# A change to a kernel

A Trainium2 kernel in Tile. Each change is traced through the code before it is run; then its result is given, and at the end why.

## The inputs

The reference program's inputs, by name, type and shape:

~~~text
x: float32 [3125, 256]
src: int32 [53125]
dst: int32 [53125]
edge_type_16: int32 [53125]
edge_weight: float32 [53125]
L0_gnn_thetas: float32 [3, 256, 256]
L0_gnn_phis: float32 [3, 256, 256]
L0_gnn_gammas: float32 [3, 256]
L0_gnn_betas: float32 [3, 256]
L1_gnn_basis1: float32 [8, 256, 256]
L1_gnn_att1: float32 [16, 8]
L1_gnn_root1: float32 [256, 256]
L1_gnn_bias1: float32 [256]
L1_gnn_ln1_g: float32 [256]
L1_gnn_ln1_b: float32 [256]
L1_gnn_basis2: float32 [8, 256, 256]
L1_gnn_att2: float32 [16, 8]
L1_gnn_root2: float32 [256, 256]
L1_gnn_bias2: float32 [256]
L1_gnn_ln2_g: float32 [256]
L1_gnn_ln2_b: float32 [256]
L2_gnn_W: float32 [256, 256]
L2_gnn_b: float32 [256]
L3_gnn_Wqkv: float32 [256, 768]
L3_gnn_bqkv: float32 [768]
L3_gnn_ln_attn_g: float32 [256]
L3_gnn_ln_attn_b: float32 [256]
L3_gnn_ln_res_g: float32 [256]
L3_gnn_ln_res_b: float32 [256]
L3_gnn_W_in: float32 [256, 1024]
L3_gnn_b_in: float32 [1024]
L3_gnn_W_out: float32 [1024, 256]
L3_gnn_b_out: float32 [256]
~~~

## The kernel

This version passes the check below. Parts that the changes do not touch are left out, as marked.

~~~python
from contextlib import ExitStack
import numpy as np
import concourse.bass as bass
import concourse.tile as tile
from concourse import mybir
from concourse._compat import with_exitstack
F32 = mybir.dt.float32
BF = mybir.dt.bfloat16
I32 = mybir.dt.int32
AF = mybir.ActivationFunctionType
OP = mybir.AluOpType
AX = mybir.AxisListType
PSUM = bass.MemoryType.PSUM
DRAM = bass.MemoryType.DRAM
N = 3125
E = 53125
D = 256
T = 25
KS = [42, 24, 22, 21, 20, 20, 19, 18, 18, 17, 17, 17, 16, 16, 15, 15, 14, 14, 14, 13, 13, 12, 11, 10, 9]
NRS = [128] * 24 + [53]
SO = [sum(KS[:j]) for j in range(T)]
S = sum(KS)
EP, EC = 125, 425
PADF = 48
EPS = 1e-5
KP = [k + 1 for k in KS]
def windows(kp, nr):
    nch = -(-nr * kp // 128)
    win = []
    for c in range(nch):
        n0 = 128 * c // kp
        n1 = min((128 * c + 127) // kp, nr - 1)
        win.append((n0, n1))
    return win
WIN = [windows(KP[j], NRS[j]) for j in range(T)]
NCH = [len(w) for w in WIN]
WID = [max(b - a + 1 for a, b in w) for w in WIN]
CO = [sum(NCH[:j]) for j in range(T)]
SC = sum(NCH)
# ... lines 40 to 44 left out
MTOT = _o
def emask_np():
    m = np.zeros((128, MTOT), np.float32)
    for j in range(T):
        kp, o, w = KP[j], MOFF[(KP[j], NRS[j])], WID[j]
        for c, (n0, n1) in enumerate(WIN[j]):
            for e in range(128):
                n = (128 * c + e) // kp
                if n <= n1:
                    m[e, o + c * w + n - n0] = 1.0
    return m
def extra():
    return {"emask": emask_np()}
ORD3 = [22, 0] + list(range(1, 22)) + [23, 24]
def bc(t, free, off=0, parts=None):
    a = t if isinstance(t, bass.AP) else t[:]
    p = list(a.ap[0])
    if parts is not None:
        p = [p[0], parts]
    return bass.AP(tensor=a.tensor, offset=a.offset + off, ap=[p] + [list(f) for f in free])
class Kern:
    def __init__(self, tc, ins, out, stop=None):
        self.tc, self.nc, self.i, self.out, self.stop = tc, tc.nc, ins, out, stop
        self.done = False
    def gather(self, out, table, idx, axis=0):
        self.nc.gpsimd.indirect_dma_start(
            out=out, out_offset=None, in_=table,
            in_offset=bass.IndirectOffsetOnAxis(ap=idx, axis=axis))
    def run(self):
        with ExitStack() as ctx:
            self.top(ctx)
    def top(self, ctx):
        tc, nc = self.tc, self.nc
        self.cst = ctx.enter_context(tc.tile_pool(name="cst", bufs=1))
        self.dr = ctx.enter_context(tc.tile_pool(name="dr", bufs=1, space=DRAM))
        self.constants()
        self.pos = self.cst.tile([128, S], I32, name="pos_nm")
        self.mask = self.cst.tile([128, S], F32, name="mask_nm")
        self.nperm = self.cst.tile([128, T], I32, name="nperm")
        self.nf = self.cst.tile([128, T], F32, name="nf")
        self.key = self.cst.tile([128, T], F32, name="keyp")
        self.flg = self.cst.tile([128, 2 * T + 5], F32, name="flg")
        nc.vector.memset(self.flg, 0.0)
        self.idxb = self.cst.tile([128, T], I32, name="idxb")
        self.etab = self.dr.tile([(2 * PADF + E) * 3], F32, name="etab")
        self.tabs = [self.dr.tile([T * 128, 257 if l == 0 else 256], F32, name=f"ptab{l}") for l in range(3)]
        self.x1t = self.dr.tile([T * 128, 256], F32, name="x1t")
        self.h1t = self.dr.tile([T * 128, 256], F32, name="h1t")
        self.yt = self.dr.tile([T * 128, 256], F32, name="yt")
        self.qvt = self.dr.tile([T * 128, 512], F32, name="qvt")
        self.kt = self.dr.tile([T * 128, 256], F32, name="kt")
        self.fl = [self.dr.tile([3, 128 * KP[j]], F32, name=f"fl{j}") for j in range(T)]
        self.xpc = ExitStack()
        xpp = self.xpc.enter_context(tc.tile_pool(name="xpp", bufs=1, side="right"))
        self.xp = [xpp.tile([128, D], F32, name=f"xp{j}") for j in range(T)]
        with ExitStack() as c0:
            self.xT = c0.enter_context(tc.tile_pool(name="xTp", bufs=1, side="right")).tile([128, 2, T * 128], F32, name="xT")
            with ExitStack() as c1:
# ... lines 103 to 105 left out
                ep = c0.enter_context(tc.tile_pool(name="em", bufs=1, side="right"))
                self.coef = ep.tile([128, SC, 16], F32, name="coef")
                self.emi = ep.tile([128, SC], I32, name="emi")
# ... lines 109 to 123 left out
        bad = self.cst.tile([1, 1], I32, name="bad")
        with tc.tile_pool(name="fin", bufs=1) as fp, tc.tile_pool(name="finp", bufs=1, space=PSUM) as fpp:
            fs = fp.tile([128, 1], F32, name="fs")
            nc.vector.tensor_reduce(fs, self.flg, AX.X, OP.add)
            ps = fpp.tile([1, 1], F32, name="fps")
# ... lines 129 to 134 left out
    def dump(self, tiles, key):
        if self.stop != key:
            return False
        for j in range(T):
            nr = NRS[j]
            self.scatter(tiles[j][:nr], j)
        self.done = True
        return True
    def scatter(self, src, j):
        nr = NRS[j]
        self.nc.gpsimd.indirect_dma_start(
            out=self.out, out_offset=bass.IndirectOffsetOnAxis(ap=self.nperm[:nr, j:j + 1], axis=0),
            in_=src, in_offset=None)
    def constants(self):
        nc, cst = self.nc, self.cst
        it = cst.tile([128, 128], I32, name="it_pf")
        nc.gpsimd.iota(it, pattern=[[1, 128]], base=0, channel_multiplier=-1)
        self.ident = cst.tile([128, 128], F32, name="ident")
        nc.vector.tensor_scalar(self.ident, it, 0.0, None, OP.is_equal)
        self.uincl = cst.tile([128, 128], F32, name="uincl")
        nc.vector.tensor_scalar(self.uincl, it, 0.0, None, OP.is_ge)
        self.ustr = cst.tile([128, 128], F32, name="ustr")
        nc.vector.tensor_scalar(self.ustr, it, 0.0, None, OP.is_gt)
        self.ltstr = cst.tile([64, 64], F32, name="ltstr")
        nc.vector.tensor_scalar(self.ltstr, it[:64, :64], 0.0, None, OP.is_lt)
        self.sh64 = cst.tile([64, 128], F32, name="sh64")
        nc.vector.tensor_scalar(self.sh64, it[:64, :], 64.0, None, OP.is_equal)
        self.ones = cst.tile([128, 128], F32, name="ones")
        nc.vector.memset(self.ones, 1.0)
        self.ioc = cst.tile([128, 128], F32, name="ioc")
        nc.gpsimd.iota(self.ioc, pattern=[[1, 128]], base=0, channel_multiplier=0,
                       allow_small_or_imprecise_dtypes=True)
        self.iocb = cst.tile([128, 128], BF, name="iocb")
        nc.vector.tensor_copy(self.iocb, self.ioc)
        self.iop = cst.tile([128, 1], F32, name="iop")
        nc.gpsimd.iota(self.iop, pattern=[[0, 1]], base=0, channel_multiplier=1,
                       allow_small_or_imprecise_dtypes=True)
        self.kcb = cst.tile([128, T], F32, name="kcb")
        for j in range(T):
            nc.vector.memset(self.kcb[:, j:j + 1], float((PADF - KS[j] - 1) * 3))
        self.real = cst.tile([128, T], F32, name="real")
        nc.vector.memset(self.real, 1.0)
        nc.vector.tensor_scalar(self.real[:, T - 1:T], self.iop, 53.0, None, OP.is_lt)
    def wL0(self, ctx):
        nc, tc = self.nc, self.tc
        wp = ctx.enter_context(tc.tile_pool(name="w0", bufs=1))
        self.w0 = [wp.tile([128, 2, 512], F32, name=f"w0_{l}") for l in range(3)]
        self.gam = wp.tile([128, 3, 2], F32, name="gam")
        self.bet = wp.tile([128, 3, 2], F32, name="bet")
# ... lines 184 to 186 left out
        with tc.tile_pool(name="w0l", bufs=2) as lp, tc.tile_pool(name="w0p", bufs=2, space=PSUM) as pp:
            for l in range(3):
                th = lp.tile([128, 2, 256], F32, name="th")
                ph = lp.tile([128, 2, 256], F32, name="ph")
# ... lines 191 to 193 left out
                for s, w in enumerate((th, ph)):
                    ps = pp.tile([128, 2, 256], F32, name="wps")
# ... lines 196 to 199 left out
    def pre(self, ctx):
        nc, tc = self.nc, self.tc
        p = ctx.enter_context(tc.tile_pool(name="pre", bufs=1))
        pp = ctx.enter_context(tc.tile_pool(name="prep", bufs=2, space=PSUM))
        p2 = ctx.enter_context(tc.tile_pool(name="prep2", bufs=2, space=PSUM))
        dsti = p.tile([EP, EC + 1], I32, name="dsti")
        nc.vector.memset(dsti[:, EC:EC + 1], -1)
        nc.sync.dma_start(dsti[:, :EC], self.i["dst"].rearrange("(p c) -> p c", p=EP))
        raw = p.tile([EP, 3, EC], I32, name="raw")
# ... lines 209 to 212 left out
        for c in range(T):
            nc.scalar.dma_start(self.xp[c][:NRS[c]], xi[c * 128:c * 128 + NRS[c]])
        lo_i = p.tile([EP, EC + 1], I32, name="lo_i")
        lob = p.tile([EP, EC + 1], BF, name="lob")
        hib = p.tile([EP, EC + 1], BF, name="hib")
# ... lines 218 to 222 left out
        hp = hctx.enter_context(tc.tile_pool(name="hist", bufs=1))
        ohl = hp.tile([EP, 64, EC + 1], BF, name="ohl")
        ohh = hp.tile([EP, 49, EC + 1], BF, name="ohh")
# ... lines 226 to 229 left out
        tabi = p.tile([EP, EC, 3], F32, name="tabi")
# ... lines 231 to 233 left out
        zt = p.tile([1, PADF * 3], F32, name="zt")
# ... lines 235 to 239 left out
        for c in range(T):
            nr = NRS[c]
            tp = p2.tile([128, 2, 128], F32, name="tp")
            for k in range(2):
                nc.tensor.transpose(tp[:, k, :nr], self.xp[c][:nr, k * 128:(k + 1) * 128], self.ident[:nr, :nr])
            nc.scalar.copy(xTo[:, :, c * 128:c * 128 + nr], tp[:, :, :nr])
        cps = pp.tile([64, 49], F32, name="cps", tag="sm")
        for c in range(EC):
            nc.tensor.matmul(cps, ohl[:, :, c], ohh[:, :, c], start=(c == 0), stop=(c == EC - 1))
        c64 = p.tile([64, 49], F32, name="c64")
        nc.vector.tensor_copy(c64, cps)
        hctx.close()
        pl = ctx.enter_context(tc.tile_pool(name="prel", bufs=1))
        pt = pl.tile([128, T, 257], F32, name="pt")
        for c in range(T):
            nr = NRS[c]
            pq = p2.tile([128, 256], F32, name="pq")
            for k in range(2):
                nc.tensor.matmul(pq[:nr], xTo[:, k, c * 128:c * 128 + nr], self.w0[0][:, k, :256], start=(k == 0), stop=(k == 1))
            nc.scalar.copy(pt[:nr, c, :256], pq[:nr])
        cp = pp.tile([128, T], F32, name="cp", tag="sm")
        nc.tensor.matmul(cp, self.ident[:64, :], bc(c64, [[2, 25]]), start=True, stop=False)
        nc.tensor.matmul(cp[:, :24], self.sh64, bc(c64, [[2, 24]], off=1), start=False, stop=True)
        cnt = p.tile([128, T], F32, name="cnt")
        nc.vector.tensor_copy(cnt, cp)
        cum = p.tile([128, T], F32, name="cum")
# ... lines 266 to 268 left out
        ep = pp.tile([128, T], F32, name="ep", tag="sm")
        nc.tensor.matmul(ep, self.uincl, cnt, start=True, stop=False)
        nc.tensor.matmul(ep, self.ones, cum, start=False, stop=True)
        epi = p.tile([128, T], I32, name="epi")
        nc.vector.tensor_copy(epi, ep)
        pay = p.tile([128, T, 5], BF, name="pay")
        e0 = p.tile([128, T], I32, name="e0")
# ... lines 276 to 281 left out
        kb = p.tile([128, T], F32, name="kb")
# ... lines 283 to 285 left out
        oh = pl.tile([128, T, 64], BF, name="ohk")
        nc.vector.tensor_tensor(oh, bc(pay, [[5, T], [0, 64]], off=2), bc(self.iocb, [[0, T], [1, 64]]), OP.is_equal)
        ce = p.tile([128, T + 1, 64], BF, name="ce")
# ... lines 289 to 291 left out
        rr = p.tile([128, 64], F32, name="rr")
        nc.vector.tensor_copy(rr, ce[:, T])
        tk = pp.tile([64, 1], F32, name="tk", tag="sm")
        nc.tensor.matmul(tk, rr, self.ones[:, 0:1], start=True, stop=True)
        tb = p.tile([64, 128], F32, name="tb")
        nc.vector.tensor_copy(tb, bc(tk, [[0, 128]]))
        bp = pp.tile([128, 64], F32, name="bp", tag="sm")
        nc.tensor.matmul(bp, self.ustr, rr, start=True, stop=False)
        nc.tensor.matmul(bp, tb, self.ltstr, start=False, stop=True)
        b_s = p.tile([128, 64], F32, name="b_s")
        nc.vector.tensor_copy(b_s, bp)
        w = p.tile([128, T, 64], F32, name="w")
        nc.vector.tensor_tensor(w, ce[:, :T], bc(b_s, [[0, T], [1, 64]]), OP.add)
        nc.vector.tensor_tensor(w, w, oh, OP.mult)
        posf = p.tile([128, T], F32, name="posf")
        nc.vector.tensor_reduce(posf, w, AX.X, OP.add)
        nc.vector.tensor_copy(pt[:, :, 256], posf)
        posi = p.tile([128, T], I32, name="posi")
        nc.vector.tensor_copy(posi, posf)
        pli = p.tile([128, T], I32, name="pli")
        plo = p.tile([128, T], F32, name="plo")
        phb = p.tile([128, T], BF, name="phb")
        nc.vector.tensor_scalar(pli, posi, 127, None, OP.bitwise_and)
        nc.vector.tensor_copy(plo, pli)
        phi_ = p.tile([128, T], I32, name="phi")
        nc.vector.tensor_scalar(phi_, posi, 7, None, OP.arith_shift_right)
        nc.vector.tensor_copy(phb, phi_)
        ohj = p.tile([128, T, T], BF, name="ohj")
        nc.vector.tensor_tensor(ohj, bc(phb, [[1, T], [0, T]]), bc(self.iocb, [[0, T], [1, T]]), OP.is_equal)
        mvp = p.tile([128, T, 5, T], BF, name="mvp")
        nc.vector.tensor_tensor(mvp, bc(ohj, [[T, T], [0, 5], [1, T]]), bc(pay, [[5, T], [1, 5], [0, T]]), OP.mult)
        ohr = p.tile([128, T, 128], BF, name="ohr")
        ip = pp.tile([128, 5, T], F32, name="ip", tag="sm")
# ... lines 325 to 327 left out
        ip_s = p.tile([128, 5, T], F32, name="ip_s")
        nc.vector.tensor_copy(ip_s, ip)
        ef = p.tile([128, T], F32, name="ef")
# ... lines 331 to 339 left out
    def spawn(self, gen):
        self.pend.append(gen)
    def tick(self, n=1):
        for _ in range(n):
            for g in list(self.pend):
                try:
                    next(g)
                except StopIteration:
                    self.pend.remove(g)
    def drain(self):
        while self.pend:
            self.tick()
    def L0(self, ctx):
        nc, tc = self.nc, self.tc
        bp = ctx.enter_context(tc.tile_pool(name="l0b", bufs=3))
        gp = ctx.enter_context(tc.tile_pool(name="l0g", bufs=9))
        wk = ctx.enter_context(tc.tile_pool(name="l0w", bufs=2))
        st = ctx.enter_context(tc.tile_pool(name="l0s", bufs=1))
        pq_ = ctx.enter_context(tc.tile_pool(name="l0pq", bufs=2, space=PSUM))
        tp_ = ctx.enter_context(tc.tile_pool(name="l0tp", bufs=2, space=PSUM))
        pp_ = ctx.enter_context(tc.tile_pool(name="l0pp", bufs=3, space=PSUM))
        ep = ctx.enter_context(tc.tile_pool(name="emp", bufs=2))
        eps_ = ctx.enter_context(tc.tile_pool(name="emps", bufs=1, space=PSUM))
        self.pend = []
        blks, sels, fls = {}, {}, {}
        att = st.tile([16, 16], F32, name="att")
        nc.scalar.dma_start(att[:, :8], self.i["L1_gnn_att1"])
        nc.scalar.dma_start(att[:, 8:], self.i["L1_gnn_att2"])
        is15 = st.tile([16, 1], F32, name="is15")
        nc.vector.tensor_scalar(is15, self.iop[:16], 15.0, None, OP.is_equal)
        def checks():
            f = self.flg
            kc = st.tile([128, T], F32, name="kc")
            nc.vector.scalar_tensor_tensor(kc, self.key, 3.0, self.kcb, OP.mult, OP.add)
            nc.vector.tensor_scalar(f[:, T:2 * T], kc, float(3 * PADF), None, OP.is_gt)
            with tc.tile_pool(name="chk", bufs=1) as cp:
                sd = cp.tile([EP, 3, EC], I32, name="c_sd")
# ... lines 377 to 381 left out
                t = cp.tile([EP, EC], F32, name="c_t")
                nc.vector.tensor_tensor(t, sd[:, 2], sd[:, 1], OP.is_lt)
                nc.vector.tensor_reduce(f[:EP, 2 * T:2 * T + 1], t, AX.X, OP.add)
                a = cp.tile([EP, 2, EC], I32, name="c_a")
                q = cp.tile([EP, 2, EC], I32, name="c_q")
                g = cp.tile([EP, 2, EC], I32, name="c_g")
                w = cp.tile([EP, 2, EC], F32, name="c_w")
                v = t
                r = cp.tile([EP, 4], F32, name="c_r")
                ri = cp.tile([EP, 2, 4], I32, name="c_ri")
                rf = cp.tile([EP, 8], F32, name="c_rf")
# ... lines 393 to 408 left out
                ps = tp_.tile([128, 2, 128], F32, name="tp")
# ... lines 410 to 413 left out
        def fetch(j):
            K, nr = KS[j], NRS[j]
            blk = bp.tile([128, KS[0] + 1, 3], F32, name="blk")
            tot = (2 * PADF + E) * 3
# ... lines 418 to 422 left out
            d = bp.tile([128, KS[0]], F32, name="dsel")
            sel = bp.tile([128, KS[0]], I32, name="sel")
# ... lines 425 to 427 left out
        def fetch2(j):
            K, nr, blk = KS[j], NRS[j], blks[j]
            nc.vector.tensor_tensor(self.flg[:nr, j:j + 1], blk[:nr, K:K + 1, 0], self.nf[:nr, j:j + 1], OP.not_equal)
            fl = bp.tile([128, 3, KP[0]], F32, name="fl")
            if nr < 128:
                nc.vector.memset(fl, 0.0)
            nc.vector.tensor_scalar(fl[:nr, 0, K:K + 1], self.iop[:nr], float(128 * j), None, OP.add)
            nc.vector.tensor_copy(fl[:nr, 1, :K + 1], blk[:nr, :K + 1, 1])
            nc.vector.tensor_tensor(fl[:nr, 2, :K], blk[:nr, :K, 2], self.mask[:nr, SO[j]:SO[j] + K], OP.mult)
            nc.vector.tensor_copy(fl[:nr, 2, K:K + 1], blk[:nr, K:K + 1, 2])
            fls[j] = fl
        def fetch_x(j):
            nr = NRS[j]
            self.gather(self.xp[j][:nr], self.i["x"], self.nperm[:nr, j:j + 1])
            yield
            yield
            tp = tp_.tile([128, 2, 128], F32, name="tp")
            for k in range(2):
                nc.tensor.transpose(tp[:, k, :nr], self.xp[j][:nr, k * 128:(k + 1) * 128], self.ident[:nr, :nr])
            yield
            nc.scalar.copy(self.xT[:, :, j * 128:j * 128 + nr], tp[:, :, :nr])
        def emprep(j):
            kp, nch, nr = KP[j], NCH[j], NRS[j]
            fl = self.fl[j]
            ema = ep.tile([KP[0], 128], F32, name="ema")
# ... lines 453 to 455 left out
            ps = eps_.tile([128, 512], F32, name="emps")
# ... lines 457 to 459 left out
            for c0 in range(0, nch, 8):
                g = min(8, nch - c0)
                et = ep.tile([16, 1024], F32, name="et16")
                ew = ep.tile([16, 1024], F32, name="ew16")
# ... lines 464 to 472 left out
                ps = eps_.tile([128, 512], F32, name="emps")
# ... lines 474 to 476 left out
        def epil(l, j, acc, stat):
            K, nr = KS[j], NRS[j]
            pq = pq_.tile([128, 512], F32, name="pq")
            for k in range(2):
# ... lines 481 to 487 left out
            tp = tp_.tile([128, 2, 128], F32, name="tp")
# ... lines 489 to 494 left out
        def x1gen(j):
            nr = NRS[j]
            tp = tp_.tile([128, 2, 128], F32, name="tp")
            for k in range(2):
                nc.tensor.transpose(tp[:nr, k, :], self.xT[:, k, j * 128:j * 128 + nr], self.ident)
            yield
            u = wk.tile([128, 256], F32, name="ptl", bufs=4)
            nc.vector.tensor_tensor(u[:nr], tp[:nr].rearrange("p a b -> p (a b)"), self.xp[j][:nr], OP.add)
            yield from self.ln(wk, u[:nr], self.xp[j][:nr], nr)
            nc.sync.dma_start(self.x1t[j * 128:j * 128 + nr], self.xp[j][:nr])
            yield
            yield from self.tr(tp_, self.xp[j], self.xT[:, :, j * 128:j * 128 + nr], nr)
        for l in range(3):
            stat = st.tile([128, 2, T, 6], F32, name=f"stat{l}")
            rl = 257 if l == 0 else 256
            if l == 0:
                fetch(0)
                fetch(1)
            for j in range(T):
                K, nr = KS[j], NRS[j]
                if l == 0:
                    if j + 2 < T:
# ... lines 517 to 521 left out
                acc = wk.tile([128, 4, 256], F32, name="acc", bufs=3)
                prev = None
                for ci, k0 in enumerate(range(0, K, 4)):
                    g = min(4, K - k0)
                    t = gp.tile([128, 4, 257], F32, name="g")
# ... lines 527 to 547 left out
            mv = st.tile([128, 2, 2], F32, name=f"mv{l}")
            for k in range(2):
                nc.vector.bn_aggr(mv[:, k], stat[:, k].rearrange("p a b -> p (a b)"))
            sc = st.tile([128, 2, 2], F32, name=f"sc{l}")
            ve = st.tile([128, 2], F32, name=f"ve{l}")
# ... lines 553 to 558 left out
            for c0 in range(0, N, 512):
# ... lines 560 to 562 left out
                for j in range(c0 // 128, (c1 + 127) // 128):
                    nr = NRS[j]
                    if l < 2:
                        pq = pp_.tile([128, 256], F32, name="pp")
                        for k in range(2):
                            nc.tensor.matmul(pq[:nr], self.xT[:, k, j * 128:j * 128 + nr], self.w0[l + 1][:, k, :256], start=(k == 0), stop=(k == 1))
                        ptl = wk.tile([128, 256], F32, name="ptl", bufs=4)
# ... lines 570 to 576 left out
    def ln(self, pool, u, out, nr):
        nc = self.nc
        st = pool.tile([128, 6], F32, name="ln_st", bufs=4)
        mv = pool.tile([128, 2], F32, name="ln_mv", bufs=4)
        rs = pool.tile([128, 1], F32, name="ln_rs", bufs=4)
        nc.vector.bn_stats(st[:nr], u)
        nc.vector.bn_aggr(mv[:nr], st[:nr])
        nc.vector.tensor_scalar(rs[:nr], mv[:nr, 1:2], EPS, None, OP.add)
        nc.scalar.activation(rs[:nr], rs[:nr], AF.Sqrt)
        yield
        nc.vector.reciprocal(rs[:nr], rs[:nr])
        nc.vector.tensor_scalar(out, u, mv[:nr, 0:1], rs[:nr], OP.subtract, OP.mult)
    def tr(self, psp, src, dst, nr, name="tp"):
        nc = self.nc
        tp = psp.tile([128, 2, 128], F32, name=name)
        for k in range(2):
            nc.tensor.transpose(tp[:, k, :nr], src[:nr, k * 128:(k + 1) * 128], self.ident[:nr, :nr])
        yield
        nc.scalar.copy(dst, tp[:, :, :nr])
    def lnf(self, *a):
        for _ in self.ln(*a):
            pass
    def bcl(self, pool, name, ap):
        t = pool.tile([128, ap.shape[0]], F32, name=name)
        self.nc.scalar.dma_start(t, ap.partition_broadcast(128))
        return t
    def L1(self, ctx):
        nc, tc = self.nc, self.tc
        wp = ctx.enter_context(tc.tile_pool(name="l1w", bufs=1))
        em = wp.tile([128, MTOT], F32, name="emask")
        nc.scalar.dma_start(em, self.i["emask"])
        basis, root, bias, lg, lb = [], [], [], [], []
        for li in (1, 2):
            b = wp.tile([128, 8, 2, 256], F32, name=f"basis{li}")
            nc.scalar.dma_start(b, self.i[f"L1_gnn_basis{li}"].rearrange("b (k p) o -> p b k o", p=128))
            basis.append(b)
            r = wp.tile([128, 2, 256], F32, name=f"root{li}")
# ... lines 614 to 617 left out
            bi = wp.tile([1, 256], F32, name=f"bias{li}")
# ... lines 619 to 622 left out
        w2 = wp.tile([128, 2, 256], F32, name="w2")
        nc.scalar.dma_start(w2, self.i["L2_gnn_W"].rearrange("(k p) o -> p k o", p=128))
        rc = wp.tile([128, T], F32, name="rc")
        nc.vector.tensor_scalar(rc, self.key, 1.0, None, OP.add)
        self.dinv = self.cst.tile([128, T], F32, name="dinv")
# ... lines 628 to 630 left out
        gp = ctx.enter_context(tc.tile_pool(name="l1g", bufs=24))
        wk = ctx.enter_context(tc.tile_pool(name="l1k", bufs=2))
        zp_ = ctx.enter_context(tc.tile_pool(name="l1z", bufs=2, space=PSUM))
        yp_ = ctx.enter_context(tc.tile_pool(name="l1y", bufs=1, space=PSUM))
        mvw = max(NCH[j] * WID[j] * 8 for j in range(T))
        def epil(li, j, zt, zs, halves):
            nr = NRS[j]
            q = len(halves) - 1
            self.evac(zs, zt, halves, q)
            y2 = yp_.tile([128, 256], F32, name="y2")
# ... lines 641 to 644 left out
            yp = yp_.tile([128, 256], F32, name="yp")
# ... lines 646 to 651 left out
            t = wk.tile([128, 256], F32, name="t")
            nc.scalar.activation(t[:nr], yp[:nr], AF.Copy, scale=rc[:nr, j:j + 1])
            u = wk.tile([128, 256], F32, name="u")
# ... lines 655 to 658 left out
            if li == 0:
                hh = wk.tile([128, 256], F32, name="hh")
# ... lines 661 to 664 left out
            else:
# ... lines 666 to 668 left out
                xt = wk.tile([128, 2, 128], F32, name="xt")
                yield from self.tr(yp_, self.xp[j], xt[:, :, :nr], nr)
                yw = yp_.tile([128, 256], F32, name="yw")
# ... lines 672 to 674 left out
                hh = wk.tile([128, 256], F32, name="hh")
                nc.scalar.activation(hh[:nr], yw[:nr], AF.Copy, scale=self.dinv[:nr, j:j + 1])
                nc.sync.dma_start(self.yt[j * 128:j * 128 + nr], hh[:nr])
        for li in range(2):
            table = (self.x1t, self.h1t)[li]
            for j in range(T):
                K, kp, nr, nch, wd = KS[j], KP[j], NRS[j], NCH[j], WID[j]
                mv = wk.tile([128, mvw], F32, name="mv")
                o = MOFF[(kp, nr)]
                nc.vector.tensor_tensor(
                    mv[:, :nch * wd * 8].rearrange("p (c w b) -> p c w b", c=nch, w=wd),
                    bc(em, [[wd, nch], [1, wd], [0, 8]], off=o),
                    bc(self.coef, [[16, nch], [0, wd], [1, 8]], off=CO[j] * 16 + li * 8), OP.mult)
                halves = [(0, min(nr, 64))] + ([(64, nr)] if nr > 64 else [])
                zt = [zp_.tile([128, 2, 512], F32, name="z") for _ in halves]
                first = [True, True]
                zs = wk.tile([128, 2, 8, 128], F32, name="zs")
                done = 0
                for c in range(nch):
                    g = gp.tile([128, 256], F32, name="gx")
                    self.gather(g, table[:N], self.emi[:, CO[j] + c:CO[j] + c + 1])
                    n0, n1 = WIN[j][c]
                    for q, (a, b) in enumerate(halves):
# ... lines 698 to 705 left out
                        first[q] = False
                    if done == 0 and len(halves) == 2 and n1 >= 64 and (c + 1 == nch or WIN[j][c + 1][0] >= 64):
                        self.evac(zs, zt, halves, 0)
                        done = 1
                    if c % 2 == 1 or kp < 16:
                        self.tick()
                self.spawn(epil(li, j, zt, zs, halves))
            self.drain()
        self.dump(self.xp, "x2")
    def evac(self, zs, zt, halves, q):
        a, b = halves[q]
        for h in range(2):
            self.nc.scalar.copy(zs[:, h, :, a:b], bc(zt[q], [[1, 8], [8, b - a]], off=h * 512))
    def L23(self, ctx):
        nc, tc = self.nc, self.tc
        wp = ctx.enter_context(tc.tile_pool(name="l3w", bufs=1))
        b2 = self.bcl(wp, "b2", self.i["L2_gnn_b"])
        wq = wp.tile([128, 2, 768], F32, name="wq")
        win = wp.tile([128, 2, 1024], F32, name="win")
        wout = wp.tile([128, 8, 256], F32, name="wout")
        bq = wp.tile([1, 768], F32, name="bq")
        bi = wp.tile([128, 8], F32, name="bi")
        bo = wp.tile([1, 256], F32, name="bo")
        gb = wp.tile([128, 4, 2], F32, name="gb")
# ... lines 730 to 741 left out
        with tc.tile_pool(name="l3wp", bufs=1, space=PSUM) as pp:
            ps = pp.tile([1, 768], F32, name="wps")
# ... lines 744 to 748 left out
            ps = pp.tile([128, 8], F32, name="bps")
# ... lines 750 to 753 left out
            for k in range(2):
                nc.vector.tensor_scalar(wq[:, k, :256], wq[:, k, :256], gb[:, 0, k:k + 1], 1.0 / 16.0, OP.mult, OP.mult)
                nc.vector.tensor_scalar(wq[:, k, 256:], wq[:, k, 256:], gb[:, 0, k:k + 1], None, OP.mult)
                nc.vector.tensor_scalar(win[:, k], win[:, k], gb[:, 2, k:k + 1], None, OP.mult)
        self.pend = []
        with ExitStack() as c1:
            gp = c1.enter_context(tc.tile_pool(name="l2g", bufs=10))
            wk = c1.enter_context(tc.tile_pool(name="l2k", bufs=3))
            pp = c1.enter_context(tc.tile_pool(name="l2p", bufs=2, space=PSUM))
            def epil2(j, acc):
                nr = NRS[j]
                u = wk.tile([128, 256], F32, name="u")
                nc.vector.scalar_tensor_tensor(u[:nr], acc[:nr], self.dinv[:nr, j:j + 1], b2[:nr], OP.mult, OP.add)
                nc.vector.scalar_tensor_tensor(u[:nr], u[:nr], 0.0, self.xp[j][:nr], OP.max, OP.add)
                yield from self.ln(wk, u[:nr], self.xp[j][:nr], nr)
                h = wk.tile([128, 256], F32, name="h")
                yield from self.ln(wk, self.xp[j][:nr], h[:nr], nr)
                yield
                ht = wk.tile([128, 2, 128], F32, name="ht")
                yield from self.tr(pp, h, ht[:, :, :nr], nr)
                qp = pp.tile([128, 768], F32, name="qp")
# ... lines 775 to 779 left out
                qs = wk.tile([128, 768], F32, name="qs")
# ... lines 781 to 784 left out
            for j in range(T):
                K, nr = KS[j], NRS[j]
                acc = wk.tile([128, 256], F32, name="acc", bufs=4)
                nc.sync.dma_start(acc[:nr], self.yt[j * 128:j * 128 + nr])
                nc.vector.tensor_scalar(acc[:nr], acc[:nr], 2.0, None, OP.mult)
                for k0 in range(0, K, 4):
                    g = gp.tile([128, 4, 256], F32, name="g2")
                    for k in range(min(4, K - k0)):
                        s = SO[j] + k0 + k
                        self.gather(g[:nr, k], self.yt[:N], self.pos[:nr, s:s + 1])
                        nc.vector.scalar_tensor_tensor(acc[:nr], g[:nr, k], self.mask[:nr, s:s + 1], acc[:nr], OP.mult, OP.add)
                    self.tick()
                self.spawn(epil2(j, acc))
            self.drain()
            if self.dump(self.xp, "x3"):
                return
        gp = ctx.enter_context(tc.tile_pool(name="l3g", bufs=12))
        wk = ctx.enter_context(tc.tile_pool(name="l3k", bufs=2))
        pp = ctx.enter_context(tc.tile_pool(name="l3p", bufs=1, space=PSUM))
        def lna(u, out, nr):
            st = wk.tile([128, 6], F32, name="la_st", bufs=4)
            mv = wk.tile([128, 2], F32, name="la_mv", bufs=4)
            rs = wk.tile([128, 2], F32, name="la_rs", bufs=4)
            nc.vector.bn_stats(st[:nr], u)
            nc.vector.bn_aggr(mv[:nr], st[:nr])
            nc.vector.tensor_scalar(rs[:nr, 0:1], mv[:nr, 1:2], EPS, None, OP.add)
            nc.scalar.activation(rs[:nr, 0:1], rs[:nr, 0:1], AF.Sqrt)
            yield
            nc.vector.reciprocal(rs[:nr, 0:1], rs[:nr, 0:1])
            nc.vector.scalar_tensor_tensor(rs[:nr, 1:2], mv[:nr, 0:1], -1.0, rs[:nr, 0:1], OP.mult, OP.mult)
            yield
            nc.scalar.activation(out, u, AF.Identity, bias=rs[:nr, 1:2], scale=rs[:nr, 0:1])
        def score(g, kk, k0, gn, sc, nr):
            pr = wk.tile([128, 4, 256], F32, name="pr", bufs=5)
            nc.vector.tensor_tensor(pr[:nr, :gn], g[:nr, :gn, :256], bc(kk, [[0, gn], [1, 256]], parts=nr), OP.mult)
            nc.vector.tensor_reduce(sc[:nr, k0:k0 + gn], pr[:nr, :gn].rearrange("p g (h d) -> p g h d", d=32), AX.X, OP.add)
        def epil3(j, sc, mb, groups):
            K, nr = KS[j], NRS[j]
            nc.vector.tensor_tensor(sc[:nr, 1:K + 1], sc[:nr, 1:K + 1], bc(mb, [[1, K], [0, 8]], parts=nr), OP.add)
            m = wk.tile([128, 3, 8], F32, name="m")
            nc.vector.tensor_reduce(m[:nr, 0], sc[:nr, :K + 1].rearrange("p k h -> p h k"), AX.X, OP.max)
            nc.vector.tensor_tensor(sc[:nr, :K + 1], sc[:nr, :K + 1], bc(m, [[0, K + 1], [1, 8]], parts=nr), OP.subtract)
            nc.scalar.activation(sc[:nr, :K + 1], sc[:nr, :K + 1], AF.Exp)
            yield
            nc.vector.tensor_reduce(m[:nr, 1], sc[:nr, :K + 1].rearrange("p k h -> p h k"), AX.X, OP.add)
            nc.vector.reciprocal(m[:nr, 2], m[:nr, 1])
            ap_ = pp.tile([128, 256], F32, name="ap", bufs=2)
            for gi, (g, k0, gn) in enumerate(groups):
                pr = wk.tile([128, 4, 256], F32, name="pr", bufs=5)
                nc.vector.tensor_tensor(pr[:nr, :gn].rearrange("p g (h d) -> p g h d", d=32),
                                        bc(g, [[512, gn], [32, 8], [1, 32]], off=256, parts=nr),
                                        bc(sc, [[8, gn], [1, 8], [0, 32]], off=k0 * 8, parts=nr), OP.mult)
                for k in range(gn):
                    nc.tensor.matmul(ap_[:nr], self.ident[:nr, :nr], pr[:nr, k], start=(k0 + k == 0), stop=(k0 + k == K))
                if gi % 2 == 1:
                    yield
            yield
            xx = wk.tile([128, 256], F32, name="xx", bufs=3)
            nc.vector.tensor_tensor(xx[:nr].rearrange("p (h d) -> p h d", d=32), ap_[:nr].rearrange("p (h d) -> p h d", d=32),
                                    bc(m, [[1, 8], [0, 32]], off=16, parts=nr), OP.mult)
            nc.vector.tensor_tensor(xx[:nr], xx[:nr], self.xp[j][:nr], OP.add)
            y = wk.tile([128, 256], F32, name="y", bufs=3)
            yield from lna(xx[:nr], y[:nr], nr)
            yield
            yt = wk.tile([128, 2, 128], F32, name="yt")
            yield from self.tr(pp, y, yt[:, :, :nr], nr)
            hp = pp.tile([128, 8, 128], F32, name="hp")
            gt = wk.tile([128, 8, 128], F32, name="gt")
            for f in range(8):
                for k in range(2):
                    nc.tensor.matmul(hp[:, f, :nr], win[:, k, f * 128:(f + 1) * 128], yt[:, k, :nr], start=(k == 0), stop=(k == 1))
                if f == 3:
                    yield
            yield
            for f in range(8):
                nc.scalar.activation(gt[:, f, :nr], hp[:, f, :nr], AF.Gelu, bias=bi[:, f:f + 1])
            yield
            op = pp.tile([128, 256], F32, name="op")
            nc.tensor.matmul(op[:nr], self.ones[0:1, :nr], bo, start=True, stop=False)
            nc.tensor.matmul(op[:nr], self.ident[:nr, :nr], self.xp[j][:nr], start=False, stop=False)
            for f in range(8):
                nc.tensor.matmul(op[:nr], gt[:, f, :nr], wout[:, f], start=False, stop=(f == 7))
            yield
            nc.vector.tensor_tensor(xx[:nr], op[:nr], xx[:nr], OP.add)
            fo = wk.tile([128, 256], F32, name="fo")
            yield from lna(xx[:nr], fo[:nr], nr)
            yield
            self.scatter(fo[:nr], j)
        for j in ORD3:
            K, nr = KS[j], NRS[j]
            kk = wk.tile([128, 256], F32, name="kk", bufs=3)
            nc.sync.dma_start(kk[:nr], self.kt[j * 128:j * 128 + nr])
            mb = wk.tile([128, KS[0]], F32, name="mb", bufs=3)
            nc.vector.tensor_scalar(mb[:nr, :K], self.mask[:nr, SO[j]:SO[j] + K], 1e30, -1e30, OP.mult, OP.add)
            sc = wk.tile([128, KP[0], 8], F32, name="sc", bufs=3)
            groups = []
            for k0 in range(0, K + 1, 4):
                gn = min(4, K + 1 - k0)
                g = gp.tile([128, 4, 512], F32, name="g3")
                for k in range(gn):
# ... lines 885 to 888 left out
                    self.gather(g[:nr, k], self.qvt[:N], self.pos[:nr, s:s + 1])
                groups.append((g, k0, gn))
                score(g, kk, k0, gn, sc, nr)
                self.tick(2 if K > 14 else 3)
            self.spawn(epil3(j, sc, mb, groups))
        self.drain()
    def slow(self, ctx):
        nc, tc = self.nc, self.tc
        P, C = EP, EC
        NT = 25
        big = ctx.enter_context(tc.tile_pool(name="sb", bufs=1))
        edst = big.tile([P, 4, C], I32, name="s_e")
# ... lines 901 to 904 left out
        efl = big.tile([P, 2, C], F32, name="s_f")
        nc.vector.tensor_copy(efl[:, 0], edst[:, 1])
        nc.sync.dma_start(efl[:, 1], self.i["edge_weight"].rearrange("(p c) -> p c", p=P))
        xs = big.tile([P, NT, 256], F32, name="s_x")
        nc.sync.dma_start(xs, self.i["x"].rearrange("(t p) d -> p t d", p=P))
        dr = ctx.enter_context(tc.tile_pool(name="sdr", bufs=1, space=DRAM))
        tab = dr.tile([N, 256], F32, name="s_tab")
        htab = dr.tile([N, 4096], F32, name="s_h")
        qvt = dr.tile([N, 768], F32, name="s_qkv")
        scd = dr.tile([E, 8], F32, name="s_sc")
        mtd = dr.tile([N, 8], F32, name="s_m")
        ps2 = ctx.enter_context(tc.tile_pool(name="sps", bufs=2, space=PSUM))
        sm = ctx.enter_context(tc.tile_pool(name="ssm", bufs=2))
        dinv = big.tile([P, NT], F32, name="s_dinv")
        cnt = big.tile([P, NT], F32, name="s_cnt")
        def trn(src, dst):
            tp = ps2.tile([128, 2, 128], F32, name="s_tp")
            for k in range(2):
                nc.tensor.transpose(tp[:, k, :P], src[:, k * 128:(k + 1) * 128], self.ident[:P, :P])
            nc.scalar.copy(dst, tp[:, :, :P])
        def segsum(acc, width, build):
            with tc.tile_pool(name="sgg", bufs=2) as g, tc.tile_pool(name="sg1", bufs=1) as g1:
                io = g1.tile([P, N], F32, name="s_io")
                nc.gpsimd.iota(io, pattern=[[1, N]], base=0, channel_multiplier=0, allow_small_or_imprecise_dtypes=True)
                nc.vector.memset(acc, 0.0)
                with tc.For_i(0, C, 1) as c:
                    ix = g.tile([P, 4], I32, name="s_ix")
                    nc.vector.tensor_copy(ix.rearrange("p (a b) -> p a b", b=1), edst[:, :, bass.ds(c, 1)])
                    fx = g.tile([P, 2], F32, name="s_fx")
                    nc.vector.tensor_copy(fx.rearrange("p (a b) -> p a b", b=1), efl[:, :, bass.ds(c, 1)])
                    msg = g.tile([P, width], F32, name="s_msg")
                    build(g, c, ix, fx, msg)
                    oh = g.tile([P, N], F32, name="s_oh")
                    nc.vector.tensor_scalar(oh, io, fx[:, 0:1], None, OP.is_equal)
                    for t in range(NT):
                        ps = ps2.tile([P, width], F32, name="s_ps")
                        nc.tensor.matmul(ps, oh[:, t * P:(t + 1) * P], msg, start=True, stop=True)
                        nc.vector.tensor_tensor(acc[:, t], acc[:, t], ps, OP.add)
        with tc.tile_pool(name="sl0", bufs=1) as b0:
            with ExitStack() as c1:
                self.wL0(c1)
                hT = b0.tile([128, 2, N], F32, name="s_hT")
                pT = b0.tile([128, 2, N], F32, name="s_pT")
                qT = b0.tile([128, 2, N], F32, name="s_qT")
                aT = b0.tile([128, 2, N], F32, name="s_aT")
                for t in range(NT):
                    trn(xs[:, t], hT[:, :, t * P:(t + 1) * P])
                for l in range(3):
                    for c0 in range(0, N, 512):
                        c1_ = min(c0 + 512, N)
                        for w, dst in enumerate((pT, qT)):
                            for o in range(2):
                                ps = ps2.tile([128, 512], F32, name="s_ps")
# ... lines 958 to 962 left out
                    with tc.For_i(0, E, P) as i:
                        sd = sm.tile([1, 2, P], I32, name="s_sd")
# ... lines 965 to 972 left out
                    stt = sm.tile([128, 2, 7, 6], F32, name="s_st")
                    mv = sm.tile([128, 2, 2], F32, name="s_mv")
                    sc = sm.tile([128, 3, 2], F32, name="s_sc2")
# ... lines 976 to 987 left out
            for t in range(NT):
                tp = ps2.tile([128, 2, 128], F32, name="s_tp")
# ... lines 990 to 993 left out
        big2 = ctx.enter_context(tc.tile_pool(name="sb2", bufs=1))
        hs = big2.tile([P, NT, 256], F32, name="s_hs")
        acc = big2.tile([P, NT, 264], F32, name="s_acc")
        with tc.tile_pool(name="sl1", bufs=1) as b1:
            nc.vector.tensor_copy(hs, xs)
            for li in (1, 2):
                with tc.tile_pool(name="sl1w", bufs=1) as bw, tc.tile_pool(name="sl1k", bufs=1) as bk:
                    bas = bw.tile([128, 8, 2, 256], F32, name="s_bas")
                    nc.sync.dma_start(bas, self.i[f"L1_gnn_basis{li}"].rearrange("b (k p) o -> p b k o", p=128))
                    attb = bw.tile([128, 128], F32, name="s_att")
                    nc.sync.dma_start(attb, self.i[f"L1_gnn_att{li}"].rearrange("r b -> (r b)").partition_broadcast(128))
                    wr = bw.tile([128, 2, 16, 256], F32, name="s_wr")
# ... lines 1006 to 1009 left out
                    for t in range(NT):
                        ht = bk.tile([128, 2, P], F32, name="s_ht")
                        trn(hs[:, t], ht)
                        ho = bk.tile([P, 4096], F32, name="s_ho")
                        for r in range(0, 16, 2):
                            ps = ps2.tile([128, 512], F32, name="s_ps")
# ... lines 1016 to 1019 left out
                def bm(g, c, ix, fx, msg):
                    gx = g.tile([P, 256], F32, name="s_gx")
                    self.gather(gx, htab.rearrange("n (r d) -> (n r) d", r=16), ix[:, 3:4])
                    nc.vector.tensor_scalar(msg[:, :256], gx, fx[:, 1:2], None, OP.mult)
                    nc.vector.memset(msg[:, 256:257], 1.0)
                segsum(acc[:, :, :257], 257, bm)
                with tc.tile_pool(name="sl1p", bufs=1) as bw, tc.tile_pool(name="sl1q", bufs=2) as bk:
                    root = bw.tile([128, 2, 256], F32, name="s_root")
# ... lines 1028 to 1035 left out
                    for t in range(NT):
                        o15 = bk.tile([P, 256], F32, name="s_o15")
                        nc.sync.dma_start(o15, htab[t * P:(t + 1) * P, 15 * 256:])
                        ht = bk.tile([128, 2, P], F32, name="s_ht")
                        trn(hs[:, t], ht)
                        ps = ps2.tile([128, 512], F32, name="s_ps")
# ... lines 1042 to 1055 left out
        def gather_tab(g, c, ix, fx, msg):
            self.gather(msg, tab[:], ix[:, 0:1])
        with tc.tile_pool(name="sl2", bufs=1) as bw, tc.tile_pool(name="sl2k", bufs=2) as bk:
            w2 = bw.tile([128, 2, 256], F32, name="s_w2")
            nc.sync.dma_start(w2, self.i["L2_gnn_W"].rearrange("(k p) o -> p k o", p=128))
            b2 = self.bcl(bw, "s_b2", self.i["L2_gnn_b"])
            for t in range(NT):
                ht = bk.tile([128, 2, P], F32, name="s_ht")
                trn(xs[:, t], ht)
                ps = ps2.tile([128, 512], F32, name="s_ps")
# ... lines 1066 to 1070 left out
            for t in range(NT):
                u = bk.tile([P, 256], F32, name="s_u")
# ... lines 1073 to 1076 left out
        with tc.tile_pool(name="sl3", bufs=1) as bw, tc.tile_pool(name="sl3k", bufs=2) as bk:
            wq = bw.tile([128, 2, 768], F32, name="s_wq")
# ... lines 1079 to 1082 left out
            for t in range(NT):
                h = bk.tile([P, 256], F32, name="s_u")
# ... lines 1085 to 1087 left out
                ht = bk.tile([128, 2, P], F32, name="s_ht")
                trn(h, ht)
                qk = bk.tile([P, 768], F32, name="s_qk")
                for a, b in ((0, 512), (512, 768)):
                    ps = ps2.tile([128, 512], F32, name="s_ps")
# ... lines 1093 to 1098 left out
            with tc.For_i(0, C, 1) as c:
                ix = sm.tile([P, 2], I32, name="s_ix2")
                nc.vector.tensor_copy(ix.rearrange("p (a b) -> p a b", b=1), edst[:, :2, bass.ds(c, 1)])
                gs = bk.tile([P, 768], F32, name="s_gs")
                gd = bk.tile([P, 768], F32, name="s_gd")
# ... lines 1104 to 1106 left out
                sc = sm.tile([P, 8], F32, name="s_s8")
                nc.vector.tensor_reduce(sc, gs[:, :256].rearrange("p (h d) -> p h d", d=32), AX.X, OP.add)
                nc.sync.dma_start(scv[:, bass.ds(c, 1), :], sc.rearrange("p (a b) -> p a b", a=1))
            with tc.tile_pool(name="s_m1", bufs=1) as mp:
                mt = mp.tile([8, N], F32, name="s_mt")
                nc.vector.memset(mt, -3e38)
                with tc.For_i(0, E, P) as i:
                    sd = sm.tile([1, 2, P], I32, name="s_sd")
                    nc.sync.dma_start(sd[:, 1], self.i["dst"][bass.ds(i, P)].rearrange("(a b) -> a b", a=1))
                    sr = sm.tile([P, 8], F32, name="s_sr")
                    nc.sync.dma_start(sr, scd[bass.ds(i, P), :])
                    tp = ps2.tile([128, 2, 128], F32, name="s_tp")
                    nc.tensor.transpose(tp[:8, 0, :P], sr, self.ident[:P, :P])
                    st = sm.tile([8, P], F32, name="s_sT")
# ... lines 1121 to 1124 left out
                for t in range(NT):
                    tp = ps2.tile([128, 2, 128], F32, name="s_tp")
                    nc.tensor.transpose(tp[:P, 0, :8], mt[:, t * P:(t + 1) * P], self.ident[:8, :8])
                    sr = sm.tile([P, 8], F32, name="s_sr")
                    nc.vector.tensor_copy(sr, tp[:P, 0, :8])
                    nc.sync.dma_start(mtd[t * P:(t + 1) * P], sr)
            def bm3(g, c, ix, fx, msg):
                gx = g.tile([P, 768], F32, name="s_g3")
                self.gather(gx, qvt[:], ix[:, 0:1])
                gm = g.tile([P, 8], F32, name="s_gm")
                self.gather(gm, mtd[:], ix[:, 1:2])
                sc = g.tile([P, 8], F32, name="s_s9")
                nc.sync.dma_start(sc.rearrange("p (a b) -> p a b", a=1), scv[:, bass.ds(c, 1), :])
                nc.vector.tensor_tensor(sc, sc, gm, OP.subtract)
                nc.scalar.activation(msg[:, 256:], sc, AF.Exp)
                nc.vector.tensor_tensor(msg[:, :256].rearrange("p (h d) -> p h d", d=32),
                                        gx[:, 512:].rearrange("p (h d) -> p h d", d=32),
                                        bc(msg, [[1, 8], [0, 32]], off=256), OP.mult)
            segsum(acc, 264, bm3)
        with tc.tile_pool(name="sl4", bufs=1) as bw, tc.tile_pool(name="sl4k", bufs=2) as bk:
# ... lines 1145 to 1147 left out
            win = bw.tile([128, 2, 1024], F32, name="s_win")
            nc.sync.dma_start(win, self.i["L3_gnn_W_in"].rearrange("(k p) o -> p k o", p=128))
            wout = bw.tile([128, 8, 256], F32, name="s_wout")
            nc.sync.dma_start(wout, self.i["L3_gnn_W_out"].rearrange("(k p) o -> p k o", p=128))
            bi = bw.tile([128, 8], F32, name="s_bi")
            with nc.allow_non_contiguous_dma(reason="small"):
                nc.sync.dma_start(bi, self.i["L3_gnn_b_in"].rearrange("(k p) -> p k", p=128))
            for t in range(NT):
                rs = bk.tile([P, 8], F32, name="s_rs")
                nc.vector.tensor_scalar(rs, acc[:, t, 256:], 1e-30, None, OP.max)
                nc.vector.reciprocal(rs, rs)
                xx = bk.tile([P, 256], F32, name="s_xx")
# ... lines 1160 to 1162 left out
                y = bk.tile([P, 256], F32, name="s_y")
# ... lines 1164 to 1168 left out
                yt = bk.tile([128, 2, P], F32, name="s_yt")
                trn(y, yt)
                gt = bk.tile([128, 8, P], F32, name="s_gt")
                for f in range(8):
                    ps = ps2.tile([128, 512], F32, name="s_ps")
# ... lines 1174 to 1176 left out
                ps = ps2.tile([128, 512], F32, name="s_ps")
# ... lines 1178 to 1182 left out
def emit(tc, ins, out, stop=None):
    Kern(tc, ins, out, stop).run()
_INS = ['x', 'src', 'dst', 'edge_type_16', 'edge_weight', 'L0_gnn_thetas', 'L0_gnn_phis', 'L0_gnn_gammas',
# ... lines 1186 to 1189 left out
def kernel(**inputs):
# ... lines 1191 to 1194 left out
    for name in _INS + ["emask"]:
        a = np.ascontiguousarray(inputs[name]) if name != "emask" else emask_np()
        arrays[f"in_{name}_dram"] = a
        args[name] = nc.dram_tensor(f"in_{name}_dram", a.shape, mybir.dt.from_np(a.dtype), kind="ExternalInput").ap()
    out = nc.dram_tensor("out_0_dram", (N, D), F32, kind="ExternalOutput").ap()
# ... lines 1200 to 1204 left out
~~~

## The check

Each version is built for the chip and then run in the instruction-level simulator with its race detector on. The run must end, and the outputs must be finite and agree with the reference within bounds. A version can fail by a data race, a semaphore race, a deadlock, NaN or inf, wrong values, a read of memory that it has not written, or a refusal by the build. The simulator fills memory that was never written with NaN and refuses most reads of bytes that still belong to an earlier tile. Tile gives a tile its slot at its first write; tiles of one tag take their slots in the order in which the code first writes them, while other ready work may be reordered; a deadlock over slots is found when the kernel is built.

## Change 1, to the kernel above

~~~diff
--- before.py
+++ after.py
@@ -339,13 +339,14 @@
         nc.scalar.dma_start(t0[3072:3125], pt[:53, 24])
     def spawn(self, gen):
         self.pend.append(gen)
-    def tick(self, n=1):
+    def tick(self, n=1, pend=None):
+        pend = self.pend if pend is None else pend
         for _ in range(n):
-            for g in list(self.pend):
+            for g in list(pend):
                 try:
                     next(g)
                 except StopIteration:
-                    self.pend.remove(g)
+                    pend.remove(g)
     def drain(self):
         while self.pend:
             self.tick()
@@ -798,6 +799,8 @@
             self.drain()
             if self.dump(self.xp, "x3"):
                 return
+        self.pend2 = []
+        self.vd = self.vg = 0
         gp = ctx.enter_context(tc.tile_pool(name="l3g", bufs=12))
         wk = ctx.enter_context(tc.tile_pool(name="l3k", bufs=2))
         pp = ctx.enter_context(tc.tile_pool(name="l3p", bufs=1, space=PSUM))
@@ -821,10 +824,11 @@
         def epil3(j, sc, mb, groups):
             K, nr = KS[j], NRS[j]
             nc.vector.tensor_tensor(sc[:nr, 1:K + 1], sc[:nr, 1:K + 1], bc(mb, [[1, K], [0, 8]], parts=nr), OP.add)
-            m = wk.tile([128, 3, 8], F32, name="m")
+            m = wk.tile([128, 3, 8], F32, name="m", bufs=4)
             nc.vector.tensor_reduce(m[:nr, 0], sc[:nr, :K + 1].rearrange("p k h -> p h k"), AX.X, OP.max)
             nc.vector.tensor_tensor(sc[:nr, :K + 1], sc[:nr, :K + 1], bc(m, [[0, K + 1], [1, 8]], parts=nr), OP.subtract)
             nc.scalar.activation(sc[:nr, :K + 1], sc[:nr, :K + 1], AF.Exp)
+            yield
             yield
             nc.vector.tensor_reduce(m[:nr, 1], sc[:nr, :K + 1].rearrange("p k h -> p h k"), AX.X, OP.add)
             nc.vector.reciprocal(m[:nr, 2], m[:nr, 1])
@@ -836,8 +840,11 @@
                                         bc(sc, [[8, gn], [1, 8], [0, 32]], off=k0 * 8, parts=nr), OP.mult)
                 for k in range(gn):
                     nc.tensor.matmul(ap_[:nr], self.ident[:nr, :nr], pr[:nr, k], start=(k0 + k == 0), stop=(k0 + k == K))
-                if gi % 2 == 1:
-                    yield
+                self.vd += 1
+                yield
+            self.pend2.append(post3(j, ap_, m))
+        def post3(j, ap_, m):
+            nr = NRS[j]
             yield
             xx = wk.tile([128, 256], F32, name="xx", bufs=3)
             nc.vector.tensor_tensor(xx[:nr].rearrange("p (h d) -> p h d", d=32), ap_[:nr].rearrange("p (h d) -> p h d", d=32),
@@ -845,6 +852,7 @@
             nc.vector.tensor_tensor(xx[:nr], xx[:nr], self.xp[j][:nr], OP.add)
             y = wk.tile([128, 256], F32, name="y", bufs=3)
             yield from lna(xx[:nr], y[:nr], nr)
+            yield
             yield
             yt = wk.tile([128, 2, 128], F32, name="yt")
             yield from self.tr(pp, y, yt[:, :, :nr], nr)
@@ -880,6 +888,9 @@
             groups = []
             for k0 in range(0, K + 1, 4):
                 gn = min(4, K + 1 - k0)
+                while self.vg - self.vd >= 12:
+                    self.tick(1)
+                self.vg += 1
                 g = gp.tile([128, 4, 512], F32, name="g3")
                 for k in range(gn):
                     if k0 + k == 0:
@@ -889,9 +900,12 @@
                     self.gather(g[:nr, k], self.qvt[:N], self.pos[:nr, s:s + 1])
                 groups.append((g, k0, gn))
                 score(g, kk, k0, gn, sc, nr)
-                self.tick(2 if K > 14 else 3)
+                self.tick(2)
+                self.tick(1 if K > 14 else 2, self.pend2)
             self.spawn(epil3(j, sc, mb, groups))
-        self.drain()
+        while self.pend or self.pend2:
+            self.tick(2)
+            self.tick(1, self.pend2)
     def slow(self, ctx):
         nc, tc = self.nc, self.tc
         P, C = EP, EC
~~~

### Trace

1. The hunks, in diff order.
   - `tick` gains `pend=None` and works on `self.pend` or a passed list.
   - L23 sets `self.pend2 = []` and `self.vd = self.vg = 0` after the layer-2 scope.
   - `m` goes from 2 slots to 4 (wk, SBUF, [128,3,8]), and a yield follows the Exp.
   - In `epil3` the yield comes after every group, with `self.vd += 1`. The tail moves to `post3(j, ap_, m)`, appended to `pend2`.
   - `post3` has one more yield after the first `lna`.
   - The group loop has a `while self.vg - self.vd >= 12` guard on tag `g3` (12 slots).
   - Ticks are now 2 on `pend`, and 1 (K > 14) or 2 on `pend2`. The closing drain loops over both lists.

2. Names and lists. `pend is None` is the test, so an empty `pend2` does not fall back to `self.pend`. L0, L1 and layer 2 call `tick()` with one list, as earlier. `post3` reads `nr`, `xx`, `y`, `ap_`, `m`, `win`, `bi`, `wout`, `bo`; `nr` is set locally, `ap_` and `m` are arguments, and the printed tail never uses K, `sc` or `groups`. `epil3` appends only to `pend2` while `pend` is iterated, over a copy. The closing `while self.pend or self.pend2` catches appends made during the drain.

3. Can the guard spin for ever? It ticks only `self.pend`, so with an empty list it would never end. G = ceil((K+1)/4): 3 for j=22, 11 for j=0, 7 for j=1, 6 for j=2..5, 5 for j=6..13, 4 for j=14..21, 3 for j=23 and 24. An `epil3` takes G+3 calls: two up to the second yield, one per group, one to append.
   - Block 0 starts with vg=3, vd=0. After its third group vd=3, and its last group enters with vg-vd = 10.
   - Block 1 starts at vg=14, vd=3, difference 11, so vg becomes 15. Two ticks take `epil3(0)` to its second yield. Group 1 sees 12, ticks once, vd=4, difference 11; vg=16. Groups 1 to 5 bring vd to 6, 8, 10, 12, 14, and group 6 makes the 14th call, which appends `post3(0)`.
   - Block 2 starts at vg=21, vd=14, difference 7.
   
   A block's own unspawned groups number at most 11, and 10 before the last. A difference of 12 therefore always includes groups of a generator still in `pend`, and each tick brings it nearer its next `vd`. The loop ends.

4. `g3` slots. `g` is last read by the `pr` multiply in `epil3`, and `vd` is raised after that line. Groups are finished in the order they were gathered. Entering with vg-vd at most 11 means the tile 12 earlier has all its readers already written in the code, so the slot wait points backwards.

5. Do several `epil3` overlap? The next block gives 2G' calls. 14 calls for j=0 fit block 1 (14 plus the guard's). 10 for j=1 fit 12; 9 fit 12 or 10; 8 fit 10 or 8; 7 fit 8. Only j=21 (7 calls, block 23 gives 6) spills, and its last call merely appends. At most one generator is thus in its `ap`/`pr` phase. `sc` (3 slots) is consumed within the following block, and `mb` likewise.

6. `ap` has two one-bank slots, and is now held until `post3`'s second call. For G=5, `epil3` appends at call 8, inside the fourth group. The `pend2` tick of that group makes call one, the next group's makes call two, which reads `ap_`. For j=0 that read falls in block 2's first group, while `ap` of j=1 is first written by call three in block 2's second group. The third `ap` comes a block later still. `m` lives over the same span; four slots are ample.

7. `post3` by calls: 2 writes `xx` and the first `la_*`; 4 writes `y`; 6 transposes; 7 copies to `yt` and starts `hp`; 8 finishes `hp`; 9 writes `gt`; 10 writes `op`; 11 adds into `xx` and takes second `la_*` tiles; 13 writes `fo`; 14 scatters. Only G calls come per block when K > 14, so about three of them run at once.

   Suspicion: could a fourth `xx` be asked for before the first one's call 11? The fourth's `la_st` would then precede the first's second `la_st` under one tag, while waiting on an `xx` slot that needs the latter: a cycle. The fourth's call 2 must come at least 9 `pend2` ticks after the first's call 2. The thinnest stretch with one tick per group is blocks 13 to 15: 5+4+4 = 13 ticks. From j=16 a block gives 8, and blocks 23 and 24 give 6 each, so successors three apart stay above 11. The first's call 13 therefore precedes the fourth's call 2. The cycle does not form.

8. Other tags at a spacing of 4 or more. `tp` is held over calls 6–7, `hp` 7–9, `op` 10–11: each single slot has its readers written before the next holder's first write. `y` (4–6), `yt` (7–8), `gt` (9–10), `fo` (13–14) fit. `la_rs` lives over 2–4 and 11–13; four later allocations take about two blocks. In the final drain one `pend2` tick per round with j=21, 23, 24 left is at most three `xx`.

9. PSUM rules. Banks: `ap` 2, `tp` 1, `hp` 2, `op` 1, six of 8. The `ap` group is still opened by `k0 + k == 0` alone in its own bank. The Trainium skill's PSUM page says a second first_mm in a bank and quadrant clears the open group's bits; the `hp` pairs run k=0, k=1 without a yield between, so each closes first. Yields within an `ap` or `op` accumulation let in only matmuls to other tiles, hence other banks. Cross-engine order per bank comes from Tile.

10. Space, in bytes per partition: printed cst tiles 8736, `xp` 25600, `l3w` 27712, `l3g` 98304, `l3k` 47456 with the new `m`; total 207808 against about 208 KiB. Growth is 192, leaving about 5,000 on the printed tiles. Part of top is left out, so whether anything else is live there is not shown.

11. Arithmetic: every operation keeps its operands and per-tile order; `xx` is updated in place after its residual use, and `scatter` uses the same `nperm` column. No new operand or engine appears.

12. Weighing. The riskiest new access is the delayed read of `ap_` and `m` in `post3`, with three tails sharing `xx`; two `ap` slots, the `m` slots and the 13-tick spacing close it. The guard terminates, and the drain empties both lists. The forecast is a pass, with a small doubt over slots and scheduling.

Verdict before the run: it passes the check (chance of passing: 90 in 100).

### Result

The version passed the check.

## Why change 1 passed

A near version deadlocked:

~~~text
DeadlockException: Deadlock detected!
Tile g3_21248 (needed by I-21251, InstDMACopy from kernel.py::70) is waiting for a slot of tag 'g3' (without tag= or offset=, a tile's tag is its name) of pool 'l3g' (bufs=12); all of that tag's slots are held by g3_20971, g3_20990, g3_21021, g3_21043, g3_21070, g3_21088, g3_21105, g3_21121, g3_21141, g3_21168, g3_21192, g3_21218.
Tile kk_21813 (needed by I-21814, InstDMACopy from kernel.py::882) is waiting for a slot of tag 'kk' (without tag= or offset=, a tile's tag is its name) of pool 'l3k' (bufs=3); all of that tag's slots are held by kk_21213, kk_21418, kk_21601.
[cut]
~~~

From that version to this one:

~~~diff
--- before.py
+++ after.py
@@ -801,4 +801,5 @@
                 return
         self.pend2 = []
+        self.vd = self.vg = 0
         gp = ctx.enter_context(tc.tile_pool(name="l3g", bufs=12))
         wk = ctx.enter_context(tc.tile_pool(name="l3k", bufs=2))
@@ -840,4 +841,5 @@
                 for k in range(gn):
                     nc.tensor.matmul(ap_[:nr], self.ident[:nr, :nr], pr[:nr, k], start=(k0 + k == 0), stop=(k0 + k == K))
+                self.vd += 1
                 yield
             self.pend2.append(post3(j, ap_, m))
@@ -887,4 +889,7 @@
             for k0 in range(0, K + 1, 4):
                 gn = min(4, K + 1 - k0)
+                while self.vg - self.vd >= 12:
+                    self.tick(1)
+                self.vg += 1
                 g = gp.tile([128, 4, 512], F32, name="g3")
                 for k in range(gn):
~~~

The place most likely to break was tag `g3` of `l3g`, with 12 slots. Each group's tile lives from its gather to the `pr` multiply in `epil3`. The deciding rules come from the check above: tiles of one tag are first written in code order, and slot deadlocks are found at build.

The near version makes two `epil3` calls per group with no guard. Blocks 22 and 0 use 3 + 11 groups. Block 1's first group is the 15th tile. Its second asks for the 16th after only two `epil3(0)` calls, the first up to the Exp and the second only passing the added yield, so block 0's 11 tiles and block 1's first fill all 12 slots.

The message agrees: `g3_21218` is the last holder, just above `kk_21213`, and `g3_21248` waits. The cycle likely closes through tag `pr`: the second group's `score` takes a `pr` tile before `epil3(0)`'s first, yet needs the waiting gather. The `kk_21813` wait likely follows from it.

Here `while self.vg - self.vd >= 12:` sees 14 + 1 - 3 = 12 and calls `self.tick(1)`. That writes the releasing multiply, raises `vd` to 4, and only then is the tile requested. Since `self.vd += 1` follows the group's last read of `g`, a difference of at most 11 means the tile twelve earlier already has its readers written.

On a chip. No chip run of this version is shown, and a pass in the simulator leaves that open.

The trace in hindsight. Steps 3 and 4 decided it: they recount as 11 at block 1's start, 12 at its second group, `vd` 4 after the tick, and 7 at block 2's start. The byte sum in step 10 also recounts, with tiles padded to 32 bytes.

Step 12, "the 13-tick spacing": 13 is the sum of blocks 13 to 15, but the smallest gap between call 2 of posts three apart is 14 (j=5 to j=8 and j=11 to j=14); 9 is enough, so the conclusion stands. Step 12 also names `ap_` and `m` as the riskiest access, while the near run points to `g3`, which step 4 had closed.

Step 9 speaks of yields within an `op` accumulation, but all `op` matmuls are written in one call; only `ap` has yields inside its group, so the conclusion stands.

Step 10 leaves part of `top` unseen; the result settles that space doubt, and the slot doubts in the build.

To carry over. When the generator that frees a pool's tiles is given more yields or fewer ticks, count, at each new tile request, how many earlier tiles already have their last reader written; for a throttle, check that its counter rises only after that reader and that its loop has a generator to advance.
